# Graph attention block followed by a relational attention block

A Trainium2 kernel in Tile, and a series of changes to it. Each change is traced through the code, then its result is given.

The fast path handles the batch in NG groups of two graphs, and each call of `turn` interleaves attention for group `y_`, the first hidden layer of group `x_` and the projections of group `z`. TensorE products collect in six PSUM `bank` slots plus one `po` and one `zo` slot, and VectorE and ScalarE move them into tagged SBUF tiles with one to four slots. The two feed-forward layers use a seven-product block scheme, in `hidden_seven` and `HiddenOut`, whose accumulators are carried from one product to the next. Data dependencies become semaphore waits, and `tc.manual_schedule` keeps chosen engines in written order inside a turn. Checks collected along the way decide at run time whether `general_path` must recompute the result.

## The inputs

The reference program's inputs, by name, type and shape:

~~~text
x: float32 [64, 256, 256]
adj: int32 [64, 256, 256]
L0_gnn_W1: float32 [256, 256]
L0_gnn_a1: float32 [512, 1]
L0_gnn_W2: float32 [256, 256]
L0_gnn_a2: float32 [512, 1]
L0_gnn_w_ff1: float32 [256, 1024]
L0_gnn_b_ff1: float32 [1024]
L0_gnn_w_ff2: float32 [1024, 256]
L0_gnn_b_ff2: float32 [256]
L0_gnn_g_ln1: float32 [256]
L0_gnn_b_ln1: float32 [256]
L0_gnn_g_ln2: float32 [256]
L0_gnn_b_ln2: float32 [256]
L1_gnn_Wq: float32 [256, 256]
L1_gnn_bq: float32 [256]
L1_gnn_Wk: float32 [256, 256]
L1_gnn_bk: float32 [256]
L1_gnn_Wv: float32 [4, 256, 256]
L1_gnn_bv: float32 [4, 256]
L1_gnn_Wo: float32 [256, 256]
L1_gnn_bo: float32 [256]
L1_gnn_W1: float32 [256, 1024]
L1_gnn_b1: float32 [1024]
L1_gnn_W2: float32 [1024, 256]
L1_gnn_b2: float32 [256]
L1_gnn_g1: float32 [256]
L1_gnn_beta1: float32 [256]
L1_gnn_g2: float32 [256]
L1_gnn_beta2: float32 [256]
~~~

## The kernel

This version passes the check below. Parts that the changes do not touch are left out, as marked.

~~~python
import math
from contextlib import ExitStack
import concourse.bass as bass
import concourse.tile as tile
from concourse import mybir
from concourse.masks import make_identity
from concourse._compat import with_exitstack
F32 = mybir.dt.float32
I32 = mybir.dt.int32
AF = mybir.ActivationFunctionType
ALU = mybir.AluOpType
AX = mybir.AxisListType
PSUM = bass.MemoryType.PSUM
P = 128
NEG = -9000000000000000.0
ALPHA = 0.2
EPS = 1e-05
@with_exitstack
def general_path(
    ctx: ExitStack,
    tc: tile.TileContext,
    x, adj,
# ... lines 23 to 26 left out
):
    nc = tc.nc
    B, N, F = x.shape
    FF = g_wf1.shape[1]
    NR = t_Wv.shape[0]
    H = 8
    DH = F // H
    KB = F // P
    FB = FF // P
    NB = N // P
    G = 2
    T = G * NB
    TN = G * N
    HPB = P // DH
    assert F == 256 and N == 256 and TN == 512 and DH == 32
    const = ctx.enter_context(tc.tile_pool(name="gconst", bufs=1))
    io = ctx.enter_context(tc.tile_pool(name="gio", bufs=2))
    work = ctx.enter_context(tc.tile_pool(name="gwork", bufs=2))
    psum = ctx.enter_context(tc.tile_pool(name="gpsum", bufs=1, space=PSUM))
    ctx.enter_context(nc.allow_non_contiguous_dma(reason="vectors, once"))
    def bank(name):
        return psum.tile([P, 512], F32, tag="g", name=name, bufs=3)
    def load(u):
        xs = io.tile([P, T, F], F32, tag="xs", name="gxs")
        nc.sync.dma_start(xs, x[bass.ds(u * G, G)].rearrange("b (c p) f -> p (b c) f", p=P))
        af = io.tile([P, T, N], F32, tag="af", name="gaf")
        nc.gpsimd.dma_start(af, adj[bass.ds(u * G, G)].rearrange("b (c p) f -> p (b c) f", p=P))
        return xs, af
    ident = const.tile([P, P], F32, name="ident")
    make_identity(nc, ident)
    neg = const.tile([P, 1], F32, name="neg")
    nc.vector.memset(neg, NEG)
    mhalf = const.tile([P, T], F32, name="mhalf")
    nc.vector.memset(mhalf, -0.5)
    def weight(w, name):
        t = const.tile([P, w.shape[0] // P, w.shape[1]], F32, name=name)
        nc.scalar.dma_start(t, w.rearrange("(c p) f -> p c f", p=P))
        return t
    def column(v, name):
        n = v.shape[0] // P
        t = const.tile([P, n], F32, name=name)
        nc.scalar.dma_start(t, v.rearrange("(c p) -> p c", p=P))
        return t
    def row(v, name):
        n = v.shape[0]
        t = const.tile([P, n], F32, name=name)
        nc.scalar.dma_start(t, bass.AP(tensor=v.tensor, offset=v.offset, ap=[[0, P], [1, n]]))
        return t
    def gat_weights(W, a, name):
        we = const.tile([P, KB, F + 1], F32, name=f"{name}we")
        nc.scalar.dma_start(we[:, :, :F], W.rearrange("(c p) f -> p c f", p=P))
        ac = column(a.rearrange("f o -> (f o)"), f"{name}a")
        ar = work.tile([P, 2 * KB, P], F32, tag="v", name=f"{name}ar", bufs=1)
        nc.vector.tensor_copy(ar, ac[:, :, None].to_broadcast([P, 2 * KB, P]))
        wt = work.tile([P, KB, F], F32, tag="h1", name=f"{name}wt", bufs=1)
# ... lines 82 to 86 left out
        wa = const.tile([P, KB, P], F32, name=f"{name}wa")
# ... lines 88 to 106 left out
    wv = const.tile([P, KB, NR, F], F32, name="wv")
# ... lines 108 to 117 left out
    def to_features(src, name, scale=None, shift=None):
        dst = work.tile([P, KB, TN], F32, tag="hT", name=name, bufs=3)
# ... lines 120 to 129 left out
    def adjacency(u, af):
        aT, off = [], []
        for b in range(G):
# ... lines 133 to 137 left out
            a = work.tile([P, NB * N], F32, tag="aT", name=f"aT{u}_{b}", bufs=4)
            nc.scalar.copy(a, ps)
            o = work.tile([P, NB * N], I32, tag="off", name=f"off{u}_{b}", bufs=2)
# ... lines 141 to 144 left out
    def gat_weighted(u, l, hT, weights, off):
# ... lines 146 to 150 left out
        wh = work.tile([P, T, F + 1], F32, tag="wh", name=f"wh{name}")
# ... lines 152 to 157 left out
        s = work.tile([P, T, N], F32, tag="s", name=f"s{name}")
# ... lines 159 to 162 left out
        nm = work.tile([P, T], F32, tag="nm", name=f"nm{name}")
        z = work.tile([P, T], F32, tag="z", name=f"z{name}")
        rz = work.tile([P, T], F32, tag="rz", name=f"rz{name}")
# ... lines 166 to 179 left out
    def add_blocks(u, name, y, res, b, lhs, rhs, n):
        ps = bank(f"{name}{u}_{b}")
        for i in range(NB):
            t = b * NB + i
            for k in range(n):
                nc.tensor.matmul(ps[:, i * F:(i + 1) * F], lhs(t, k), rhs(b, k),
                                 start=(k == 0), stop=(k == n - 1))
        bt = slice(b * NB, (b + 1) * NB)
        nc.vector.tensor_tensor(y[:, bt, :].rearrange("p t f -> p (t f)"), ps,
                                res[:, bt, :].rearrange("p t f -> p (t f)"), ALU.add)
    def normed(u, l, y):
        st = work.tile([P, T, 6], F32, tag="st", name=f"st{u}_{l}")
        mv = work.tile([P, T, 2], F32, tag="mv", name=f"mv{u}_{l}")
        ve = work.tile([P, T], F32, tag="ve", name=f"ve{u}_{l}")
        rs = work.tile([P, T], F32, tag="rs", name=f"rs{u}_{l}")
# ... lines 195 to 203 left out
    def affine(u, l, xn, g, b):
        r = work.tile([P, T, F], F32, tag="res", name=f"res{u}_{l}")
        nc.gpsimd.tensor_mul(r, xn, g[:, None, :].to_broadcast([P, T, F]))
        nc.gpsimd.tensor_add(r, r, b[:, None, :].to_broadcast([P, T, F]))
        return r
    def feed_forward(u, l, hT, wi, bi, func, wo_, res):
        h1 = work.tile([P, FB, TN], F32, tag="h1", name=f"h1{u}_{l}", bufs=1)
# ... lines 211 to 216 left out
        y = work.tile([P, T, F], F32, tag="y", name=f"yf{u}_{l}")
# ... lines 218 to 221 left out
    def attention(u, hT, aT):
        qk = []
        for w, c, name in ((wq, bq, "q"), (wk, bk, "k")):
            d = work.tile([P, KB, TN], F32, tag=name, name=f"{name}{u}", bufs=1)
# ... lines 226 to 233 left out
        v = work.tile([P, T, NR * F], F32, tag="v", name=f"v{u}", bufs=1)
# ... lines 235 to 243 left out
        oT = work.tile([P, KB, TN], F32, tag="oT", name=f"oT{u}", bufs=1)
        isd = 1.0 / math.sqrt(DH)
        def weighted(b, h):
# ... lines 247 to 249 left out
            ps = psum.tile([P, NB, N], F32, tag="s", name=f"sp{n}", bufs=2)
# ... lines 251 to 254 left out
            nm = work.tile([P, 3, NB], F32, tag="hm", name=f"hm{n}", bufs=4)
            nc.vector.tensor_reduce(nm[:, 0, :], ps, AX.X, ALU.max)
            nc.vector.tensor_scalar(nm[:, 0, :], nm[:, 0, :], -isd, None, op0=ALU.mult)
            e = work.tile([P, NB, N], F32, tag="e", name=f"e{n}", bufs=3)
# ... lines 259 to 264 left out
        def applied(b, h, e, po):
            m, a = divmod(h, HPB)
            hp = slice(a * DH, (a + 1) * DH)
            n = f"{u}_{b}_{h}"
            pt = psum.tile([P, NB * N], F32, tag="pt", name=f"pt{n}", bufs=2)
            for j in range(NB):
                for i in range(NB):
                    nc.tensor.transpose(pt[:, j * N + i * P:j * N + (i + 1) * P],
                                        e[:, i, j * P:(j + 1) * P], ident)
            er = work.tile([P, NR, NB * N], F32, tag="er", name=f"er{n}", bufs=2)
            for r in range(NR):
                nc.vector.scalar_tensor_tensor(er[:, r, :], aT[b], float(r), pt,
                                               op0=ALU.is_equal, op1=ALU.mult)
            for r in range(NR):
                for j in range(NB):
                    nc.tensor.matmul(po[hp, m, :],
                                     v[:, b * NB + j, r * F + h * DH:r * F + (h + 1) * DH],
                                     er[:, r, j * N:(j + 1) * N],
                                     start=(r == 0 and j == 0),
                                     stop=(r == NR - 1 and j == NB - 1))
        heads = [(b, h) for b in range(G) for h in range(H)]
        ahead = [weighted(*heads[0]), weighted(*heads[1])]
        for n, (b, h) in enumerate(heads):
            if h == 0:
                po = psum.tile([P, KB, N], F32, tag="o", name=f"po{u}_{b}")
# ... lines 290 to 295 left out
    with tc.For_i(0, B // G, 1) as at:
# ... lines 297 to 301 left out
        hT = work.tile([P, KB, TN], F32, tag="hT", name=f"gT{u}", bufs=3)
# ... lines 303 to 311 left out
        y = work.tile([P, T, F], F32, tag="y", name=f"yg{u}")
# ... lines 313 to 324 left out
        y = work.tile([P, T, F], F32, tag="y", name=f"yo{u}")
# ... lines 326 to 344 left out
):
    nc = tc.nc
    B, N, F = x.shape
    FF = g_wf1.shape[1]
    H = 8
    DH = F // H
    KB = F // P
    FB = FF // P
    NB = N // P
    G = 2
    T = G * NB
    TN = G * N
    NG = B // G
    HPB = P // DH
    WX = F + 4
    WH = F + 2
    assert F == 256 and N == 256 and TN == 512 and DH == 32
    const = ctx.enter_context(tc.tile_pool(name="const", bufs=1))
    io = ctx.enter_context(tc.tile_pool(name="io", bufs=2))
    work = ctx.enter_context(tc.tile_pool(name="work", bufs=2))
    psum = ctx.enter_context(tc.tile_pool(name="psum", bufs=1, space=PSUM))
    ctx.enter_context(nc.allow_non_contiguous_dma(reason="vectors, once"))
    def bank(name):
        return psum.tile([P, 512], F32, tag="g", name=name, bufs=6)
    Q = P // 32
    def load_x(u):
        xq = io.tile([P, KB, TN], F32, tag="xq", name=f"xq{u}", bufs=1)
        xu = x[G * u:G * (u + 1)].rearrange("b (n r) (k q c) -> q k r (b n) c", r=32, k=KB, c=32)
        for q in range(Q):
            for k in range(KB):
                nc.sync.dma_start(xq[q * 32:(q + 1) * 32, k, :].rearrange("r (n c) -> r n c", c=32), xu[q, k])
        g[u].update(xq=xq)
    def load_rows(u):
        y = io.tile([P, T, F], F32, tag="y", name=f"y{u}", bufs=4)
        nc.sync.dma_start(y, x[G * u:G * (u + 1)].rearrange("b (c p) f -> p (b c) f", p=P))
        g[u].update(y=y)
    def load_adjacency(u):
        aq = io.tile([P, T, N], I32, tag="aq", name=f"aq{u}", bufs=1)
# ... lines 383 to 389 left out
    def load_first():
        h1 = work.tile([P, FB, TN], F32, tag="h1", name="first", bufs=1)
        for u in range(2):
            y = io.tile([P, T, F], F32, tag="y", name=f"y{u}", bufs=4)
# ... lines 394 to 397 left out
    ident = const.tile([P, P], F32, name="ident")
    make_identity(nc, ident)
    ones = const.tile([P, DH], F32, name="ones")
    nc.vector.memset(ones, 1.0)
    mhalf = const.tile([P, T], F32, name="mhalf")
    nc.vector.memset(mhalf, -0.5)
    low = const.tile([P, KB * N // 32], F32, name="low")
    nc.gpsimd.memset(low, 0.0)
    lowg = const.tile([P, T], F32, name="lowg")
    nc.gpsimd.memset(lowg, 0.0)
    high = const.tile([P, T], F32, name="high")
    nc.gpsimd.memset(high, 0.0)
    other = const.tile([P, NG], F32, name="other")
    def weight(w, name):
        t = const.tile([P, w.shape[0] // P, w.shape[1]], F32, name=name)
        nc.sync.dma_start(t, w.rearrange("(c p) f -> p c f", p=P))
        return t
    def columns(vs, name, queue, tag):
        ns = [v.shape[0] // P for v in vs]
        rows = work.tile([P, KB, TN], F32, tag=tag, name=f"{name}r", bufs=1)[:, 0, 0:P]
        t = const.tile([P, sum(ns)], F32, name=name)
# ... lines 419 to 427 left out
    def row(v, name, t=None):
        n = v.shape[0]
        if t is None:
            t = const.tile([P, n], F32, name=name)
        nc.sync.dma_start(t, bass.AP(tensor=v.tensor, offset=v.offset, ap=[[0, P], [1, n]]))
        return t
    def gat_weights():
        w1s = work.tile([P, KB, F], F32, tag="hT", name="gw1")
        nc.scalar.dma_start(w1s, g_W1.rearrange("(c p) f -> p c f", p=P))
        w2e = work.tile([P, KB, WX], F32, tag="wh", name="gw2e")
        nc.sync.dma_start(w2e[:, :, :F], g_W2.rearrange("(c p) f -> p c f", p=P))
        a1, a2 = columns([v.rearrange("f o -> (f o)") for v in (g_a1, g_a2)], "ga", nc.scalar, "k")
        def transposed(w, name):
            wt = work.tile([P, KB, F], F32, tag="e", name=f"{name}t")
# ... lines 442 to 455 left out
        we = const.tile([P, KB, WX], F32, name="gwe")
# ... lines 457 to 471 left out
    wv = const.tile([P, KB, 2, F], F32, name="wv")
# ... lines 473 to 479 left out
    def seven(w, name):
        h = FF // 2
        a11, a12, a21, a22 = (w[:, k, o * h:(o + 1) * h] for o in range(2) for k in range(2))
        s1, s2, s4 = (const.tile([P, h], F32, name=f"{name}s{n}") for n in (1, 2, 4))
# ... lines 484 to 488 left out
    def seven_out(w, name):
# ... lines 490 to 492 left out
        t1, t2, t4 = (const.tile([P, FB // 2, h], F32, name=f"{name}t{n}") for n in (1, 2, 4))
# ... lines 494 to 506 left out
    def scaled(w, scale):
        for k in range(KB):
            nc.gpsimd.tensor_scalar(w[:, k], w[:, k], scale[:, k:k + 1], 1.0, op0=ALU.mult, op1=ALU.mult)
# ... lines 510 to 536 left out
    rows = work.tile([P, T, 2 * F], F32, tag="v", name="rows", bufs=1)
    for n, (rb, v) in enumerate(((rb1, g_bf2), (rb2, t_bo), (rb3, t_b2))):
        nc.gpsimd.tensor_add(rb, rb, row(v, None, rows[:, n, :F]))
    mark = {}
    def behind(*names):
        stack = ExitStack()
        for n in names:
            stack.enter_context(tc.issue_after(mark[n].ins))
        return stack
    def to_features(src, name, copies=(nc.scalar.copy, nc.vector.tensor_copy)):
        dst = work.tile([P, KB, TN], F32, tag="hT", name=name)
# ... lines 548 to 553 left out
    def adjacency(u, aq):
        aT = work.tile([P, T, N], I32, tag="aT", name=f"aT{u}")
        nc.vector.transpose(aT.rearrange("p t n -> p (t n)"), aq.rearrange("p t n -> p (t n)"))
        return aT
    def normed_features(u, l, xn, natural=False, queues=(nc.sync,)):
        yt = work.tile([P, Q, KB, T, 32], F32, tag="yt", name=f"yt{u}_{l}", bufs=1)
        for t in range(T):
            mark["transposed"] = nc.vector.transpose(
                yt[:, :, :, t].rearrange("p q k r -> p k q r"),
                xn[:, t].rearrange("p (k q c) -> p k q c", k=KB, c=32))
        if natural:
            hT = work.tile([P, KB, TN], F32, tag="hT", name=f"hT{u}_{l}")
            to = hT.rearrange("c k (t a r) -> c (k t) a r", a=Q, r=32)
            for q in range(Q):
                for a in range(Q):
                    move = nc.gpsimd.tensor_copy if q == a else nc.sync.dma_start
                    move(to[q * 32:(q + 1) * 32, :, a], yt[a * 32:(a + 1) * 32, q].rearrange("c k t r -> c (k t) r"))
            return [hT[:, k] for k in range(KB)]
        hT = work.tile([P, Q, KB, T, 32], F32, tag="hT", name=f"hT{u}_{l}")
        n = 0
        for q in range(Q):
            for a in range(Q):
                to, at = hT[q * 32:(q + 1) * 32, a], yt[a * 32:(a + 1) * 32, q]
                if q == a:
                    nc.gpsimd.tensor_copy(to, at)
                else:
                    mark["placed"] = queues[n % len(queues)].dma_start(to, at)
                    n += 1
        return [hT[:, :, k].rearrange("p a t r -> p t a r") for k in range(KB)]
    def early_first(z):
        d = g[z]
        d["aT"] = work.tile([P, T, N], I32, tag="aT", name=f"aT{z}")
# ... lines 586 to 593 left out
    def checked(u, aq):
        a = aq.rearrange("p t n -> p (t n)")
        nc.vector.scalar_tensor_tensor(a, a, 1.0, a, op0=ALU.subtract, op1=ALU.mult,
                                       accum_out=other[:, u:u + 1])
    def projected(u, hT, blocks, xp):
        if xp is None:
            xp = work.tile([P, T, WX], F32, tag="wh", name=f"xp{u}")
# ... lines 601 to 607 left out
    def score_rows(u, l, wh, c):
        rows = bank(f"rows{u}_{l}")
        for t in range(T):
            nc.tensor.transpose(rows[:, t * P:(t + 1) * P],
                                wh[:, t, c:c + 1].to_broadcast([P, P]), ident)
        return rows
    class Softmax:
        def __init__(s, u, l, wh, rows, c):
            s.u, s.wh, s.rows, s.c = u, wh, rows, c
            s.s = (work.tile([P, T, N], F32, tag="s", name=f"s{u}_{l}", bufs=1) if u > 1 else
                   work.tile([P, 2 * T, N], F32, tag="e", name=f"s{u}_{l}")[:, :T])
            s.z = work.tile([P, T], F32, tag="z", name=f"z{u}_{l}")
        def block(s, b):
            return s.s[:, b * NB:(b + 1) * NB, :].rearrange("p t n -> p (t n)")
        def scores(s, b):
            for t in range(b * NB, (b + 1) * NB):
                nc.scalar.activation(s.s[:, t, :], s.rows[:, b * N:(b + 1) * N], AF.Identity,
                                     bias=s.wh[:, t, s.c:s.c + 1])
            nc.vector.scalar_tensor_tensor(s.block(b), s.block(b), ALPHA, s.block(b), op0=ALU.mult, op1=ALU.max)
        def exp(s, b):
            nc.scalar.activation(s.block(b), s.block(b), AF.Exp)
        def masks(s, b):
            for t in range(b * NB, (b + 1) * NB):
                nc.vector.scalar_tensor_tensor(s.s[:, t, :], s.s[:, t, :], 1.0, g[s.u]["aT"][:, t, :],
                                               op0=ALU.mult, op1=ALU.mult, accum_out=s.z[:, t:t + 1])
        def shares(s):
            nc.vector.reciprocal(s.z, s.z)
            nc.gpsimd.tensor_add(lowg, lowg, s.z)
        def all(s):
            for b in range(G):
                s.scores(b)
                s.exp(b)
                s.masks(b)
            s.shares()
        def scaled(s, w):
            for t in range(T):
                nc.scalar.activation(s.wh[:, t, :w], s.wh[:, t, :w], AF.Copy, scale=s.z[:, t:t + 1])
    def gat_first(u, s, xp, hp=None, blocks=range(T)):
        if hp is None:
            hp = work.tile([P, T, WX], F32, tag="wh", name=f"hp{u}")
# ... lines 648 to 655 left out
    def add_blocks(u, name, y, b, lhs, rhs, n):
        ps = bank(f"{name}{u}_{b}")
        for i in range(NB):
            t = b * NB + i
            for k in range(n):
                nc.tensor.matmul(ps[:, i * F:(i + 1) * F], lhs(t, k), rhs(b, k),
                                 start=(k == 0), stop=(k == n - 1))
        yb = y[:, b * NB:(b + 1) * NB, :].rearrange("p t f -> p (t f)")
        mark["summed"] = nc.vector.tensor_tensor(yb, ps, yb, ALU.add)
    def normed(u, l, y, blocks=range(T)):
        applied_norm(y, *norm(u, l, y, blocks))
    def moments(u, l, y, blocks, mv=None):
        n = f"{u}_{l}_{blocks[0]}"
        st = work.tile([P, T, 6], F32, tag="st", name=f"st{n}", bufs=1)
        if mv is None:
            mv = work.tile([P, T, 2], F32, tag="mv", name=f"mv{n}")
        for t in blocks:
            nc.vector.bn_stats(st[:, t, :], y[:, t, :])
            nc.vector.bn_aggr(mv[:, t, :], st[:, t, :])
        return mv
    def norm(u, l, y, blocks=range(T), mv=None):
        n, t0 = f"{u}_{l}_{blocks[0]}", blocks[0]
        bt = slice(t0, t0 + len(blocks))
        mv = moments(u, l, y, blocks if mv is None else blocks[len(blocks) // 2:], mv)
        rs = work.tile([P, T], F32, tag="rs", name=f"rs{n}")
        nm = work.tile([P, T], F32, tag="nm", name=f"nm{n}")
        nc.gpsimd.tensor_scalar(rs[:, bt], mv[:, bt, 1], EPS, 0.0, op0=ALU.add, op1=ALU.add)
        nc.gpsimd.tensor_tensor(rs[:, bt], rs[:, bt], mhalf[:, bt], ALU.pow)
        if l == 3:
            nc.gpsimd.tensor_add(high[:, bt], high[:, bt], mv[:, bt, 0])
        return blocks, mv, rs, nm
    def applied_norm(y, blocks, mv, rs, nm, part=None, gpsimd=False):
        bt = slice(blocks[0], blocks[0] + len(blocks))
        if part is None or part[0] == blocks[0]:
            nc.vector.scalar_tensor_tensor(nm[:, bt], mv[:, bt, 0], -1.0, rs[:, bt],
                                           op0=ALU.mult, op1=ALU.mult)
        for t in part or blocks:
            if gpsimd:
                nc.gpsimd.tensor_scalar(y[:, t, :], y[:, t, :], rs[:, t:t + 1], nm[:, t:t + 1],
                                        op0=ALU.mult, op1=ALU.add)
                continue
            mark["normed"] = nc.scalar.activation(y[:, t, :], y[:, t, :], AF.Identity,
                                                  bias=nm[:, t:t + 1], scale=rs[:, t:t + 1])
    def affine(y, g_, b_):
        times(y, g_)
        plus(y, b_)
    def times(y, g_):
        nc.vector.tensor_mul(y, y, g_[:, None, :].to_broadcast(list(y.shape)))
    def plus(y, b_):
        nc.vector.tensor_add(y, y, b_[:, None, :].to_broadcast(list(y.shape)))
    def hidden_seven(u, l, hT, w, bi, func, d, tt):
        a11, a12, a22, s1, s2, s3, s4 = w
        quarter = [[hT[k][:, b * NB:(b + 1) * NB] for b in range(G)] for k in range(KB)]
        def moving(n):
            return tt[:, n * N:(n + 1) * N].rearrange("p (t a r) -> p t a r", t=NB, r=32)
        def sub(n, x_, y_):
            nc.vector.tensor_tensor(moving(n), x_, y_, ALU.subtract)
        sub(0, quarter[0][1], quarter[0][0])
        sub(1, quarter[1][1], moving(0))
# ... lines 715 to 718 left out
        def out(h, o, b):
            f = o * FB // 2 + 2 * h
            return d["h1"][:, f:f + 2, b * N:(b + 1) * N]
        def product(ps, h, w_, m, first):
            for i in range(2):
                f = 2 * h + i
                nc.tensor.matmul(ps[:, i * N:(i + 1) * N], w_[:, f * P:(f + 1) * P], m,
                                 start=first and i == 0, stop=True,
                                 skip_group_check=True)
        def pair(ps):
            return ps.rearrange("p (f n) -> p f n", f=2)
        def copied(h, o, b, ps):
            mark["copied"] = nc.scalar.copy(out(h, o, b), pair(ps))
        def added(h, o, b):
            mark["added"] = nc.vector.tensor_tensor(out(h, o, b), pair(one[h]), out(h, o, b), ALU.add)
        def done(h, o, b, ps=None):
            for i in range(2):
                f = o * FB // 2 + 2 * h + i
                y = d["h1"][:, f, b * N:(b + 1) * N]
                nc.scalar.activation(y, y if ps is None else ps[:, i * N:(i + 1) * N], func,
                                     bias=bi[:, f:f + 1])
        def step(name):
# ... lines 741 to 749 left out
            elif n == "5":
                product(two[h], h, s1, moving(0), True)
                copied(h, 1, 1, two[h])
                mark["fifth"] = mark["copied"]
            elif n == "3":
                product(two[h], h, s4, quarter[1][1], False)
# ... lines 756 to 765 left out
            elif n == "s":
                done(h, 1, 1)
            else:
                product(one[h], h, a22, moving(3), False)
                done(h, 1, 0, one[h])
        def steps(names):
            for name in names.split():
                step(name)
        return steps
    class HiddenOut:
        def __init__(s, u, l, y, h1, w, sums):
            K2 = FB // 2
            s.n, s.y, s.w, s.s = f"{l}_{u}", y, w, sums
            s.a = [h1[:, k * K2:(k + 1) * K2, b * N:(b + 1) * N] for b in range(2) for k in range(2)]
            s.ps = {}
        def sums(s, *which):
            a11, a12, a21, a22 = s.a
            s1, s2, s3, s4 = s.s
            for n in which:
                o, x_, y_, op = ((s1, a21, a22, ALU.add), (s2, s1, a11, ALU.subtract),
                                 (s3, a11, a21, ALU.subtract), (s4, a12, s2, ALU.subtract))[n - 1]
                mark["quarters"] = nc.vector.tensor_tensor(o, x_, y_, op)
        def product(s, n):
            b11, b21, b22, t1, t2, t3, t4 = s.w
            K2, F2 = FB // 2, F // 2
            if n in (1, 2, 5):
                s.ps[n] = bank(f"yf{n}_{s.n}")
            for old, new in ((1, 6), (6, 7), (7, 4), (5, 3)):
                if n == new:
                    s.ps[n] = s.ps[old]
            a, w_ = {1: (s.a[0], b11), 2: (s.a[1], b21), 5: (s.s[0], t1), 6: (s.s[1], t2),
                     3: (s.s[3], b22), 7: (s.s[2], t3), 4: (s.a[3], t4)}[n]
            for i in range(NB):
                for k in range(K2):
                    nc.tensor.matmul(s.ps[n][:, i * F2:(i + 1) * F2], a[:, k, i * P:(i + 1) * P], w_[:, k, :],
                                     start=n in (1, 2, 5) and i == 0 and k == 0, stop=True,
                                     skip_group_check=True)
        def add(s, n):
            b, o = {1: (0, 0), 2: (0, 0), 5: (1, 1), 6: (0, 1), 3: (0, 1), 7: (1, 1), 4: (1, 0)}[n]
            F2 = F // 2
            yq = s.y[:, b * NB:(b + 1) * NB, o * F2:(o + 1) * F2]
            mark["out"] = nc.vector.tensor_tensor(yq, s.ps[n][:, :F].rearrange("p (i f) -> p i f", i=NB), yq, ALU.add)
        def __call__(s, *which):
            for n in which:
                s.product(n)
                s.add(n)
    def out_sums(u, l):
        two = [work.tile([P, HPB, NB * N], F32, tag=t, name=f"{t}q{u}_{l}") for t in ("e", "ea")]
        return [t[:, :, i * N:(i + 1) * N] for t in two for i in range(2)]
    def projection(u, hT, name, w, c):
        d = work.tile([P, KB, TN], F32, tag=name, name=f"{name}{u}", bufs=1)
        def step(m):
            ps = bank(f"{name}p{u}_{m}")
            for k in range(KB):
                nc.tensor.matmul(ps, w[:, k, m * P:(m + 1) * P], hT[k],
                                 start=(k == 0), stop=(k == KB - 1))
            nc.scalar.activation(d[:, m, :], ps, AF.Identity, bias=c[:, m:m + 1])
        return d, step
    def values(u, hT, blocks, v=None):
        if v is None:
            v = work.tile([P, T, 2 * F], F32, tag="v", name=f"v{u}", bufs=1)
        wvf = wv.rearrange("p c r f -> p c (r f)")
        for t in blocks:
            ps = bank(f"vp{u}_{t}")
            for k in range(KB):
                nc.tensor.matmul(ps, hT[k][:, t * P:(t + 1) * P], wvf[:, k, :],
                                 start=(k == 0), stop=(k == KB - 1))
            nc.vector.tensor_tensor(v[:, t, :], ps, rbv, ALU.add)
        return v
    isd = 1.0 / math.sqrt(DH)
    def weighted(u, b, m, q, k_, aT):
# ... lines 837 to 844 left out
        e = work.tile([P, HPB, NB * N], F32, tag="e", name=f"e{n}")
        ea = work.tile([P, HPB, NB * N], F32, tag="ea", name=f"ea{n}")
        ab = aT[:, b * NB:(b + 1) * NB, :].rearrange("p t n -> p (t n)")
        for a in range(HPB):
            mark[f"exp{b * KB + m}"] = nc.scalar.activation(e[:, a, :], ps[a], AF.Exp, scale=isd)
        return b, m, ab, e, ea
    def masked(b, m, ab, e, ea, pairs=(0, 2)):
        for a in pairs:
            nc.vector.tensor_tensor(ea[:, a:a + 2, :], e[:, a:a + 2, :],
                                    ab[:, None, :].to_broadcast([P, 2, NB * N]), ALU.mult)
    def node_sums(b, m, ab, e, ea):
        es = work.tile([P, HPB, N], F32, tag="es", name=f"es_{b}_{m}")
        mark[f"summed{b * KB + m}"] = nc.vector.tensor_add(es, e[:, :, 0:N], e[:, :, N:2 * N])
        return e, ea, es
    def applied(b, m, v, e, ea, es, po, zo):
        terms = [(j, v[:, b * NB + j, r * F + m * P:r * F + (m + 1) * P], w)
                 for r, w in ((0, e), (1, ea)) for j in range(NB)]
        for n, (j, vs, w) in enumerate(terms):
            for a in range(HPB):
                hp = slice(a * DH, (a + 1) * DH)
                nc.tensor.matmul(po[hp, m * N:(m + 1) * N], vs[:, hp], w[:, a, j * N:(j + 1) * N],
                                 start=(n == 0), stop=(n == len(terms) - 1))
        for a in range(HPB):
            nc.tensor.matmul(zo[a * DH:(a + 1) * DH, m * N:(m + 1) * N], ones, es[:, a, :],
                             start=True, stop=True)
    def divided(u, b, po, zo, oT):
        rz = work.tile([P, KB * N], F32, tag="s" if u < NG - 1 else "yt", name=f"rz{u}_{b}", bufs=1)
        rq = work.tile([P, KB * N // 32], F32, tag="rq", name=f"rq{u}_{b}")
        nc.vector.transpose(rz, zo)
        nc.vector.reciprocal(rq, rz.rearrange("p (n r) -> p n r", r=32)[:, :, 0])
        nc.gpsimd.tensor_add(low, low, rq)
        nc.vector.transpose(rz.rearrange("p (n r) -> p n r", r=32),
                            rq[:, :, None].to_broadcast([P, KB * N // 32, 32]))
        mark[f"divided{b}"] = nc.vector.tensor_tensor(
            oT[:, :, b * N:(b + 1) * N], po.rearrange("p (m n) -> p m n", m=KB),
            rz.rearrange("p (m n) -> p m n", m=KB), ALU.mult)
    def early(z):
        d = g[z]
        xT = work.tile([P, KB, TN], F32, tag="hT", name=f"xT{z}")
        nc.vector.transpose(xT.rearrange("p k n -> p (k n)"), d["xq"].rearrange("p k n -> p (k n)"))
        d["xT"] = [xT[:, k] for k in range(KB)]
    def early_adjacency(z):
        g[z]["aT"] = adjacency(z, g[z]["aq"])
    def project(z, blocks=range(T)):
        d = g[z]
        d["xp"] = projected(z, d["xT"], blocks, d.get("xp"))
    def first_scores(z):
        d = g[z]
        d["m"] = Softmax(z, 0, d["xp"], score_rows(z, 0, d["xp"], F + 2), F + 3)
    def second_scores(z):
        d = g[z]
        d["m"] = Softmax(z, 1, d["hp"], score_rows(z, 1, d["hp"], F), F + 1)
    def first_softmax(z):
        first_scores(z)
        g[z]["m"].all()
        g[z]["m"].scaled(WH)
    def second_softmax(z):
        second_scores(z)
        g[z]["m"].all()
        g[z]["m"].scaled(F)
    def first_sums(z, blocks=range(T)):
        d = g[z]
        d["hp"] = gat_first(z, d["m"].s, d["xp"], None if blocks[0] == 0 else d["hp"], blocks)
    def second_sums(z):
        d = g[z]
# ... lines 910 to 917 left out
    def out_pieces(u, y, h1):
        if u == NG - 2:
            s = [work.tile([P, T, N], F32, tag="s", name=f"sq{u}", bufs=1),
                 work.tile([P, T, WX], F32, tag="wh", name=f"wq{u}")[:, :, :N]]
            s += [io.tile([P, T, N], F32, tag=t, name=f"sq{u}_{t}", bufs=1) for t in ("xq", "aq")]
        else:
            s = out_sums(u, 1)
        end = HiddenOut(u, 1, y, h1, w2s, s)
        end.sums(1, 2, 4, 3)
        for n, p in enumerate((1, 2, 5, 6, 3, 7, 4)):
            end(p)
            if n in (4, 6):
                finish(u, y, n // 6)
            yield
    def stored(u, y, bt):
        b = slice(G * u + bt.start // NB, G * u + bt.stop // NB)
        nc.sync.dma_start(out[b].rearrange("b (c p) f -> p (b c) f", p=P), y[:, bt, :])
    def finish(u, y, b):
        normed(u, 3, y, range(b * NB, (b + 1) * NB))
        bt = slice(b * NB, (b + 1) * NB)
        affine(y[:, bt, :], rg4, rb4)
        stored(u, y, bt)
    def first_hidden(x_):
        X = g[x_]
        hT = X["hT"]
        if x_ == 0:
            hT = [h.rearrange("p (t a r) -> p t a r", t=T, r=32) for h in hT]
        X["h1"] = work.tile([P, FB, TN], F32, tag="h1", name=f"h1{x_}_0", bufs=1)
        tt = work.tile([P, Q, KB, T, 32], F32, tag="yt", name=f"tt{x_}_0", bufs=1)
        return hidden_seven(x_, 0, hT, wf1s, bf1, AF.Relu, X,
                            tt.rearrange("p q k t r -> p (q k t r)"))
    def piece():
        if left:
            next(left[0], None)
    def turn(y_, x_, z):
        Y, X, Z = (g.get(u) for u in (y_, x_, z))
        hT, y = Y["hT"], Y["y"]
        quads = [(b, m) for b in range(G) for m in range(KB)]
        q, query = projection(y_, hT, "q", wq, bq)
        k_, key = projection(y_, hT, "k", wk, bk)
        oT = q
        acc = [None] * G
        e = {}
        def scores(n):
            e[n] = weighted(y_, *quads[n], q, k_, Y["aT"])
        def masks(n, *pairs):
            masked(*e[n], *pairs)
        def totals(n):
            e[n] = node_sums(*e[n])
        def sums(n):
            b, m = quads[n]
            if m == 0:
                acc[b] = [psum.tile([P, 512], F32, tag=t_, name=f"{t_}{y_}_{b}") for t_ in ("po", "zo")]
            applied(b, m, v, *e.pop(n), *acc[b])
        def shares(b):
            divided(y_, b, *acc[b], oT)
        def out_(b):
            add_blocks(y_, "yop", y, b, lambda t, k: oT[:, k, t * P:(t + 1) * P],
                       lambda b, k: wo[:, k, :], KB)
        def first(names, ends=0):
            if X:
                steps(names)
            else:
                for _ in range(ends):
                    piece()
        order = tc.manual_schedule(engines={getattr(mybir.EngineType, n) for n in
                                            ("PE", "SP", "DVE", "Activation")[:4 if X else 2]})
        with order:
            query(0)
            query(1)
            if X:
                applied_norm(X["y"], *X.pop("n"))
            last = norm(waiting[0][0], 3, waiting[0][1]) if waiting else None
            key(0)
            key(1)
            if X:
                X["hT"] = normed_features(x_, 0, X["y"])
                times(X["y"], rg1)
            scores(0)
            if z + 1 < NG:
                load_x(z + 1)
            if X:
                masks(0)
                totals(0)
            v = values(y_, hT, range(0, T // 2))
            if not X:
                masks(0)
                totals(0)
            if waiting:
                applied_norm(waiting[0][1], *last)
            if X:
                v = values(y_, hT, range(T // 2, T), v)
            steps = first_hidden(x_) if X else None
            scores(1)
            if not X:
                v = values(y_, hT, range(T // 2, T), v)
            if Z:
                early(z)
            masks(1)
            totals(1)
            sums(0)
            first("2a 1a 5a", 1)
            scores(2)
            sums(1)
            if X:
                shares(0)
            first("3a 6a", 1)
            if not X:
                with behind("out"):
                    shares(0)
            masks(2, (0,))
            first("2b 1b")
            masks(2, (2,))
            first("5b 7a 3b ra 6b")
            totals(2)
            first("4a 7b rb")
            if X:
                plus(X["y"], rb1)
            scores(3)
            first("sa sb", 2)
            masks(3)
            totals(3)
            if Z:
                project(z, range(0, T // 2))
            first("4b")
            sums(2)
            sums(3)
            if not Z:
                shares(1)
            if X:
                out = HiddenOut(x_, 0, X["y"], X["h1"], wf2s, out_sums(x_, 0))
                if Z:
                    out.sums(1, 2)
            if Z:
                shares(1)
            out_(0)
            mv = moments(y_, 2, y, range(NB))
            piece()
            if Z:
                project(z, range(T // 2, T))
            if Z:
                early_adjacency(z)
            elif X:
                out.sums(1)
                out(1, 2)
                out.sums(2)
            out_(1)
            piece()
            if Z:
                first_scores(z)
            n = norm(y_, 2, y, mv=mv)
            if Z:
                out(1)
                Z["m"].scores(0)
                Z["m"].scores(1)
                Z["m"].exp(0)
                Z["m"].exp(1)
                out.sums(4)
                out(2, 5)
            elif X:
                out(5)
                out.sums(3)
            applied_norm(y, *n)
            if Z:
                Z["m"].masks(0)
                Z["m"].masks(1)
                Z["m"].shares()
                Z["m"].scaled(WH)
            if X:
                out(6)
                if not Z:
                    out.sums(4)
                if Z:
                    hT = normed_features(y_, 2, y, queues=(nc.sync, nc.scalar))
                    out(3)
                    out.sums(3)
                else:
                    out(7, 3)
            if not Z:
                piece()
                hT = to_features(y, f"h3T{y_}")
                hT = [h.rearrange("p (t a r) -> p t a r", t=T, r=32) for h in hT]
                if not X:
                    affine(y, rg3, rb3)
            if waiting:
                affine(waiting[0][1], rg4, rb4)
                stored(*waiting.pop(), slice(0, T))
            if z + 1 < NG:
                load_rows(z + 1)
# ... lines 1107 to 1115 left out
            tt = work.tile([P, HPB, NB * N], F32, tag="e", name=f"tt{y_}_1")
            second = hidden_seven(y_, 1, hT, w1s, b1, AF.Gelu, Y, tt.rearrange("p a n -> p (a n)"))
            if X:
                out.add(4)
                n = norm(x_, 1, X["y"], mv=n)
            h1 = Y["h1"] = work.tile([P, FB, TN], F32, tag="h1", name=f"h1{y_}_1", bufs=1)
            second("2a 1a 2b 1b")
            second("5a 5b")
            if X:
                applied_norm(X["y"], *n, [0])
            if Z:
                affine(y, rg3, rb3)
            second("3a")
            if X:
                applied_norm(X["y"], *n, [1])
            second("3b")
            if X:
                applied_norm(X["y"], *n, [2, 3], True)
            second("6a 6b ra rb 7a 7b")
            if X and not Z:
                affine(y, rg3, rb3)
            if Z:
                X["hT"] = normed_features(x_, 1, X["y"], natural=True)
            elif X:
                X["hT"] = to_features(X["y"], f"h2T{x_}", (nc.vector.tensor_copy,) * 2)
            second("sa sb 4a 4b")
            if y_ >= NG - 2:
                pieces = out_pieces(y_, y, h1)
                if X:
                    left.append(pieces)
                    affine(X["y"], rg2, rb2)
                else:
                    for _ in pieces:
                        pass
                return
            second_scores(z)
            out = HiddenOut(y_, 1, y, h1, w2s, out_sums(y_, 1))
            out.product(1)
            out.sums(1, 2)
            Z["m"].scores(0)
            out.add(1)
            out.product(5)
            Z["m"].scores(1)
            Z["m"].exp(0)
            Z["m"].exp(1)
            out.add(5)
            out.sums(4, 3)
            out(2)
            Z["m"].masks(0)
            out(6)
            Z["m"].masks(1)
            Z["m"].shares()
            Z["m"].scaled(F)
            out(3)
# ... lines 1170 to 1175 left out
            out(4)
            waiting.append((y_, y))
    waiting = []
    with tc.manual_schedule(engines={mybir.EngineType.PE, mybir.EngineType.SP}):
        for stage in (early_first, project, first_softmax):
            stage(0)
        early_first(1)
        next(fold)
        for stage in (project, first_softmax):
            stage(1)
        first_sums(0)
        next(fold)
        second_softmax(0)
        first_sums(1)
        next(fold)
        second_softmax(1)
        applied_norm(g[0]["y"], *norm(0, 0, g[0]["y"], mv=second_sums(0)))
        next(fold)
        g[0]["hT"] = to_features(g[0]["y"], "h1T0")
        with behind("summed"):
            for u in range(2):
                checked(u, g[u]["aq"])
        affine(g[0]["y"], rg1, rb1)
        load_x(2)
        load_rows(2)
        load_adjacency(2)
        first_hidden(0)("2a 1a 2b 1b 5a 5b 3a 3b 6a ra 6b rb 7a sa 7b sb 4a 4b")
        first = HiddenOut(0, 0, g[0]["y"], g[0]["h1"], wf2s, out_sums(0, 0))
        first.sums(1, 2, 4, 3)
        first(1, 2, 5, 6, 3, 7, 4)
        normed(0, 1, g[0]["y"])
        g[1]["n"] = norm(1, 0, g[1]["y"], mv=second_sums(1))
        g[0]["hT"] = to_features(g[0]["y"], "h2T0")
        affine(g[0]["y"], rg2, rb2)
        next(fold)
        for u in range(NG):
            turn(u, u + 1, u + 2)
    c = work.tile([P, 4], F32, tag="mv", name="checks")
    for n, v in enumerate((low, lowg, high, other)):
        nc.vector.tensor_reduce(c[:, n:n + 1], v, AX.X, ALU.add)
    s = work.tile([P, 1], F32, tag="ve", name="checked")
    nc.vector.tensor_reduce(s, c[:, 0:3], AX.X, ALU.add)
    good = work.tile([P, 2], F32, tag="z", name="good")
    nc.vector.tensor_scalar(good[:, 0:1], s, 1e30, None, op0=ALU.is_le)
# ... lines 1220 to 1225 left out
def tile_gat_layer__then__relational_attention_layer(ctx: ExitStack, tc: tile.TileContext, *args):
    nc = tc.nc
    keep = ctx.enter_context(tc.tile_pool(name="keep", bufs=1))
    bad = keep.tile([1, 1], I32, name="bad")
    narrow_path(tc, *args, bad)
    with tc.If(nc.values_load(bad[0:1, 0:1], min_val=0, max_val=P) > 0):
        general_path(tc, *args)
_INS = [
# ... lines 1234 to 1240 left out
def kernel(**inputs):
# ... lines 1242 to 1246 left out
    for name in _INS:
        a = _np.ascontiguousarray(inputs[name])
        arrays[f"in_{name}_dram"] = a
        args.append(nc.dram_tensor(f"in_{name}_dram", a.shape, mybir.dt.from_np(a.dtype), kind="ExternalInput").ap())
    shape = inputs["x"].shape
    args.append(nc.dram_tensor("out_0_dram", shape, F32, kind="ExternalOutput").ap())
# ... lines 1253 to 1257 left out
~~~

## The check

Each version is built for the chip and then run in the instruction-level simulator with its race detector on. The run must end, and the outputs must be finite and agree with the reference within bounds. A version can fail by a data race (a PSUM bank conflict among them), a semaphore race, a deadlock, NaN or inf, wrong values, a read of memory that it has not written, or a refusal by the build. The simulator fills memory that was never written with NaN and refuses most reads of bytes that still belong to an earlier tile. Tile gives a tile its slot at its first write; tiles of one tag take their slots in the order in which the code first writes them, while other ready work may be reordered; a deadlock over slots is found when the kernel is built.

## Change 1, to the kernel above

~~~diff
--- before.py
+++ after.py
@@ -1016,25 +1016,33 @@
             masks(1)
             totals(1)
             sums(0)
-            first("2a 1a 5a", 1)
-            scores(2)
-            sums(1)
-            if X:
+            if X:
+                scores(2)
+                first("2a 1a 2b")
+                masks(2, (0,))
+                first("5a 6a")
+                masks(2, (2,))
+                first("3a")
+                sums(1)
+                scores(3)
                 shares(0)
-            first("3a 6a", 1)
-            if not X:
+                first("1b ra 5b")
+                totals(2)
+                first("3b 6b 7a 7b rb 4a")
+                plus(X["y"], rb1)
+                first("sa sb")
+            else:
+                piece()
+                scores(2)
+                sums(1)
+                piece()
                 with behind("out"):
                     shares(0)
-            masks(2, (0,))
-            first("2b 1b")
-            masks(2, (2,))
-            first("5b 7a 3b ra 6b")
-            totals(2)
-            first("4a 7b rb")
-            if X:
-                plus(X["y"], rb1)
-            scores(3)
-            first("sa sb", 2)
+                masks(2)
+                totals(2)
+                scores(3)
+                piece()
+                piece()
             masks(3)
             totals(3)
             if Z:
~~~

In turns with `X`, the change re-interleaves `first_hidden`'s steps with attention, issuing 6a before 3a and `scores(3)` before `shares(0)`, and gives turns without `X` their own sequence. Two things are to be checked: whether `scores(3)` finds four free `bank` slots and free `e` and `ea` slots at its new place, and whether the `h1` quarter fed by 3a and 6a is complete when `ra` reads it.

`weighted` takes its exponentials from `ps[a]` for `HPB` = 4 values of `a`, and `bank` has `bufs=6`. Written before `scores(3)` are 2a, 1a, 2b, 5a, 6a and 3a. Open then are `one[0]`, which 4a needs, and the accumulator of 2b, while `two[0]` ends with 3a: 2 + 4 = 6. `sums(0)` and `sums(1)` come earlier, so the two-slot tags `e` and `ea` have room. The first place holds.

`added` stores `pair(one[h])` plus `out(h, o, b)`, so it reads `h1`. Step 3 accumulates into `two[h]`, which `added` cannot take, so `copied` stores it. Steps 3 and 6 of `hidden_seven` go to one quarter, (0, 1): 3a fills it and 6a adds to it.

The diff writes `first("5a 6a")` before `first("3a")`. In `turn(0, 1, 2)` 5a's copy fills quarter (1, 1) only. The `added` of 6a reads quarter (0, 1) in the single `h1` slot, whose bytes still belong to `first_hidden(0)`. That read is refused, and 3a's copy would erase the sum before `ra`.

Verdict: it reads memory that it has not written, or goes out of bounds.

Result: the version read memory that it had not written, or went out of bounds.

~~~text
RuntimeError: Attempt to read data for sbuf tensor h11_0_877 (id: 104) accessed memory that's potentially conflicting with
  - h10_0_560 (line 945, id: 75)
~~~

## Change 2, to the kernel above

~~~diff
--- before.py
+++ after.py
@@ -873,6 +873,7 @@
         nc.vector.transpose(rz, zo)
         nc.vector.reciprocal(rq, rz.rearrange("p (n r) -> p n r", r=32)[:, :, 0])
         nc.gpsimd.tensor_add(low, low, rq)
+        yield
         nc.vector.transpose(rz.rearrange("p (n r) -> p n r", r=32),
                             rq[:, :, None].to_broadcast([P, KB * N // 32, 32]))
         mark[f"divided{b}"] = nc.vector.tensor_tensor(
@@ -970,7 +971,7 @@
                 acc[b] = [psum.tile([P, 512], F32, tag=t_, name=f"{t_}{y_}_{b}") for t_ in ("po", "zo")]
             applied(b, m, v, *e.pop(n), *acc[b])
         def shares(b):
-            divided(y_, b, *acc[b], oT)
+            return divided(y_, b, *acc[b], oT)
         def out_(b):
             add_blocks(y_, "yop", y, b, lambda t, k: oT[:, k, t * P:(t + 1) * P],
                        lambda b, k: wo[:, k, :], KB)
@@ -993,6 +994,7 @@
             if X:
                 X["hT"] = normed_features(x_, 0, X["y"])
                 times(X["y"], rg1)
+                nc.gpsimd.dma_start(X["y"], rb1[:, None, :].to_broadcast([P, T, F]), accum_op=ALU.add)
             scores(0)
             if z + 1 < NG:
                 load_x(z + 1)
@@ -1011,45 +1013,60 @@
             scores(1)
             if not X:
                 v = values(y_, hT, range(T // 2, T), v)
-            if Z:
-                early(z)
             masks(1)
-            totals(1)
+            if not X:
+                totals(1)
             sums(0)
-            first("2a 1a 5a", 1)
-            scores(2)
-            sums(1)
-            if X:
-                shares(0)
-            first("3a 6a", 1)
-            if not X:
+            if X:
+                scores(2)
+                first("2a 1a")
+                totals(1)
+                first("2b")
+                masks(2, (0,))
+                first("5a 6a")
+                masks(2, (2,))
+                first("3a")
+                sums(1)
+                scores(3)
+                first("5b")
+                totals(2)
+                if Z:
+                    early(z)
+                first("7a 1b")
+                divide = shares(0)
+                next(divide)
+                first("ra 3b 6b")
+                next(divide, None)
+                first("4a 7b")
+                if Z:
+                    project(z, range(0, T // 2))
+                first("rb")
+                first("sa sb")
+            else:
+                piece()
+                scores(2)
+                sums(1)
+                piece()
                 with behind("out"):
-                    shares(0)
-            masks(2, (0,))
-            first("2b 1b")
-            masks(2, (2,))
-            first("5b 7a 3b ra 6b")
-            totals(2)
-            first("4a 7b rb")
-            if X:
-                plus(X["y"], rb1)
-            scores(3)
-            first("sa sb", 2)
+                    for _ in shares(0):
+                        pass
+                masks(2)
+                totals(2)
+                scores(3)
+                piece()
+                piece()
             masks(3)
             totals(3)
-            if Z:
-                project(z, range(0, T // 2))
             first("4b")
             sums(2)
             sums(3)
-            if not Z:
-                shares(1)
             if X:
                 out = HiddenOut(x_, 0, X["y"], X["h1"], wf2s, out_sums(x_, 0))
-                if Z:
-                    out.sums(1, 2)
+                out.sums(1)
+            for _ in shares(1):
+                pass
             if Z:
-                shares(1)
+                out.sums(2)
             out_(0)
             mv = moments(y_, 2, y, range(NB))
             piece()
@@ -1058,7 +1075,6 @@
             if Z:
                 early_adjacency(z)
             elif X:
-                out.sums(1)
                 out(1, 2)
                 out.sums(2)
             out_(1)
~~~

The change reorders the `X` turn's steps, splits `divided` with a `yield`, moves `early(z)` and `project` later and earlier respectively, and adds `rb1` by an accumulating DMA. Two things are to be checked: whether the `h1` quarter fed by 3a and 6a is right with 6a written first, and whether `load_x(z + 1)` can still wait for `early(z)` to release `xq`.

`added(h, o, b)` writes `pair(one[h])` plus the old `out(h, o, b)`, so its target must already be filled. Step 3 accumulates into `two[h]`, which `added` never takes, so it reaches `h1` through `copied`. In `hidden_seven`, products 3 and 6 both feed quarter (0, 1), 6 from the accumulator of product 1. The copy of 3a must therefore come before the add of 6a.

The diff writes `first("5a 6a")`, then `first("3a")`. The tag `h1` has `bufs=1`. In `turn(0, 1, 2)` the tile of `first_hidden(1)` has taken that slot, and 5a fills quarter (1, 1). The add of 6a reads quarter (0, 1), which the new tile has not written and whose bytes still belong to the tile of `first_hidden(0)`. The check refuses this read.

`load_x(z + 1)` waits on SP for the single `xq` slot, which the transpose in `early(z)` frees. `early(z)` needs an `hT` slot, freed by `values` before `scores(1)`. No `nc.sync` line stands between the two, so this place holds.

Verdict: it reads memory that it has not written, or goes out of bounds.

Result: the version read memory that it had not written, or went out of bounds.

~~~text
RuntimeError: Attempt to read data for sbuf tensor h11_0_878 (id: 104) accessed memory that's potentially conflicting with
  - h10_0_560 (line 946, id: 75)
~~~

## Change 3, to the kernel above

~~~diff
--- before.py
+++ after.py
@@ -993,6 +993,7 @@
             if X:
                 X["hT"] = normed_features(x_, 0, X["y"])
                 times(X["y"], rg1)
+                nc.gpsimd.dma_start(X["y"], rb1[:, None, :].to_broadcast([P, T, F]), accum_op=ALU.add)
             scores(0)
             if z + 1 < NG:
                 load_x(z + 1)
@@ -1011,45 +1012,54 @@
             scores(1)
             if not X:
                 v = values(y_, hT, range(T // 2, T), v)
-            if Z:
-                early(z)
             masks(1)
-            totals(1)
+            if not X:
+                totals(1)
             sums(0)
-            first("2a 1a 5a", 1)
-            scores(2)
-            sums(1)
-            if X:
+            if X:
+                scores(2)
+                first("2a 1a")
+                totals(1)
+                first("2b")
+                masks(2, (0,))
+                first("5a 6a")
+                masks(2, (2,))
+                first("3a")
+                sums(1)
+                scores(3)
+                first("5b")
+                totals(2)
+                if Z:
+                    early(z)
+                first("7a 1b ra 3b 6b 4a 7b")
                 shares(0)
-            first("3a 6a", 1)
-            if not X:
+                if Z:
+                    project(z, range(0, T // 2))
+                first("rb")
+                first("sa sb")
+            else:
+                piece()
+                scores(2)
+                sums(1)
+                piece()
                 with behind("out"):
                     shares(0)
-            masks(2, (0,))
-            first("2b 1b")
-            masks(2, (2,))
-            first("5b 7a 3b ra 6b")
-            totals(2)
-            first("4a 7b rb")
-            if X:
-                plus(X["y"], rb1)
-            scores(3)
-            first("sa sb", 2)
+                masks(2)
+                totals(2)
+                scores(3)
+                piece()
+                piece()
             masks(3)
             totals(3)
-            if Z:
-                project(z, range(0, T // 2))
             first("4b")
             sums(2)
             sums(3)
-            if not Z:
-                shares(1)
             if X:
                 out = HiddenOut(x_, 0, X["y"], X["h1"], wf2s, out_sums(x_, 0))
-                if Z:
-                    out.sums(1, 2)
+                out.sums(1)
+            shares(1)
             if Z:
-                shares(1)
+                out.sums(2)
             out_(0)
             mv = moments(y_, 2, y, range(NB))
             piece()
@@ -1058,7 +1068,6 @@
             if Z:
                 early_adjacency(z)
             elif X:
-                out.sums(1)
                 out(1, 2)
                 out.sums(2)
             out_(1)
~~~

The change reorders the `X` turn's hidden steps around attention, moves `early(z)` behind `totals(2)`, and replaces `plus(X["y"], rb1)` by an accumulating DMA. Two things are to be checked: whether the DMA into `X["y"]` is ordered after `times` and before `HiddenOut.add`, and whether the `h1` quarter fed by 3a and 6a is right with 6a written first.

`times(X["y"], rg1)` writes the tile on DVE. The next line issues the GpSimd DMA with `accum_op=ALU.add` on the same tile, and `HiddenOut.add` later reads and writes slices of it. The Trainium skill's page on DMA lets accumulation run from GpSimd and asks for a wait around other accesses of those bytes. All three accesses name one tile, so tracked dependencies supply the waits, and `plus` is gone, so `rb1` is added once. The first place holds.

`added` computes `pair(one[h])` plus `out(h, o, b)` into `out(h, o, b)`. Step 3 accumulates into `two[h]`, which `added` does not take, so it is stored by `copied`. Steps 3 and 6 of `hidden_seven` both go to quarter (0, 1), so 3a must fill it first.

Here `first("5a 6a")` stands before `first("3a")`. In `turn(0, 1, 2)` 5a has written only quarter (1, 1) of the new tile. The add of 6a reads quarter (0, 1) of the one `h1` slot, which still holds bytes of `first_hidden(0)`, and the read is refused.

Verdict: it reads memory that it has not written, or goes out of bounds.

Result: the version read memory that it had not written, or went out of bounds.

~~~text
RuntimeError: Attempt to read data for sbuf tensor h11_0_878 (id: 104) accessed memory that's potentially conflicting with
  - h10_0_560 (line 945, id: 75)
~~~

## Change 4, to the kernel above

~~~diff
--- before.py
+++ after.py
@@ -981,7 +981,7 @@
                 for _ in range(ends):
                     piece()
         order = tc.manual_schedule(engines={getattr(mybir.EngineType, n) for n in
-                                            ("PE", "SP", "DVE", "Activation")[:4 if X else 2]})
+                                            ("PE", "SP", "DVE", "Activation")[:4 if X else 3]})
         with order:
             query(0)
             query(1)
~~~

The change adds DVE to the engines that `tc.manual_schedule` keeps in written order in the turn without `X`. Two things are to be checked: whether every slot that a DVE instruction of that turn needs is released by work written before it, and whether the edge from `behind("out")` agrees with the written DVE order around `shares(0)`.

Only the turn with `y_` = NG - 1 has no `X`. `ea` and `es` have two slots: `masks(2)` and `totals(2)` follow `sums(0)`, and `masks(3)` and `totals(3)` follow `sums(1)`. `rz` takes the single `yt` slot, and `shares(1)` stands after all of `shares(0)`. The pieces' `s`, `wh`, `xq` and `aq` tiles replace tiles of earlier turns. `mv` has two slots, held by `moments(y_, 2, y, range(NB))` and the fifth piece's `finish`; the seventh piece takes a third after `applied_norm(y, *n)`. Seven `piece()` calls (1 + 1 + 2 + 1 + 1 + 1) precede the first write of the next `h1`.

Each of these waits points to earlier written work, so the written order can be run. The first place holds.

The `piece()` in `first("3a 6a", 1)` is the second one and runs `end(2)`, whose `add` sets `mark["out"]` to a DVE instruction. `with behind("out")` is the next statement. The edge goes from that add to `shares(0)`, and written DVE order has the same direction, so no circle forms.

Verdict: it passes the check.

Result: the version passed the check.

## Change 5, to the kernel above

~~~diff
--- before.py
+++ after.py
@@ -873,6 +873,7 @@
         nc.vector.transpose(rz, zo)
         nc.vector.reciprocal(rq, rz.rearrange("p (n r) -> p n r", r=32)[:, :, 0])
         nc.gpsimd.tensor_add(low, low, rq)
+        yield
         nc.vector.transpose(rz.rearrange("p (n r) -> p n r", r=32),
                             rq[:, :, None].to_broadcast([P, KB * N // 32, 32]))
         mark[f"divided{b}"] = nc.vector.tensor_tensor(
@@ -970,7 +971,7 @@
                 acc[b] = [psum.tile([P, 512], F32, tag=t_, name=f"{t_}{y_}_{b}") for t_ in ("po", "zo")]
             applied(b, m, v, *e.pop(n), *acc[b])
         def shares(b):
-            divided(y_, b, *acc[b], oT)
+            return divided(y_, b, *acc[b], oT)
         def out_(b):
             add_blocks(y_, "yop", y, b, lambda t, k: oT[:, k, t * P:(t + 1) * P],
                        lambda b, k: wo[:, k, :], KB)
@@ -993,6 +994,7 @@
             if X:
                 X["hT"] = normed_features(x_, 0, X["y"])
                 times(X["y"], rg1)
+                nc.gpsimd.dma_start(X["y"], rb1[:, None, :].to_broadcast([P, T, F]), accum_op=ALU.add)
             scores(0)
             if z + 1 < NG:
                 load_x(z + 1)
@@ -1006,39 +1008,56 @@
             if waiting:
                 applied_norm(waiting[0][1], *last)
             if X:
-                v = values(y_, hT, range(T // 2, T), v)
+                v = values(y_, hT, range(T // 2, T - 1), v)
             steps = first_hidden(x_) if X else None
             scores(1)
             if not X:
                 v = values(y_, hT, range(T // 2, T), v)
-            if Z:
-                early(z)
             masks(1)
-            totals(1)
+            if not X:
+                totals(1)
             sums(0)
-            first("2a 1a 5a", 1)
-            scores(2)
-            sums(1)
-            if X:
-                shares(0)
-            first("3a 6a", 1)
-            if not X:
+            if X:
+                scores(2)
+                first("2a 1a")
+                totals(1)
+                first("2b")
+                masks(2, (0,))
+                first("5a")
+                v = values(y_, hT, range(T - 1, T), v)
+                first("3a 6a")
+                masks(2, (2,))
+                sums(1)
+                scores(3)
+                first("5b")
+                totals(2)
+                if Z:
+                    early(z)
+                first("7a 1b")
+                divide = shares(0)
+                next(divide)
+                first("ra 3b 6b")
+                next(divide, None)
+                first("4a 7b")
+                if Z:
+                    project(z, range(0, T // 2))
+                first("rb")
+                first("sa sb")
+            else:
+                piece()
+                scores(2)
+                sums(1)
+                piece()
                 with behind("out"):
-                    shares(0)
-            masks(2, (0,))
-            first("2b 1b")
-            masks(2, (2,))
-            first("5b 7a 3b ra 6b")
-            totals(2)
-            first("4a 7b rb")
-            if X:
-                plus(X["y"], rb1)
-            scores(3)
-            first("sa sb", 2)
+                    for _ in shares(0):
+                        pass
+                masks(2)
+                totals(2)
+                scores(3)
+                piece()
+                piece()
             masks(3)
             totals(3)
-            if Z:
-                project(z, range(0, T // 2))
             first("4b")
             sums(2)
             sums(3)
~~~

The change turns `divided` into a generator, returns it from `shares`, reorders the `X` turn's steps, delays the last `values` block, and adds `rb1` by an accumulating DMA. Two things are to be checked: whether `v`'s block `T - 1` is written before `sums(2)` reads it, and whether every `shares` call is run to its end so that both halves of `oT` are written.

`values` fills `v` in the turn with `X` by `range(0, T // 2)`, `range(T // 2, T - 1)` and `range(T - 1, T)`, that is blocks 0 and 1, then 2, then 3. The third call is written between `first("5a")` and `first("3a 6a")`. `applied` reads `v[:, b * NB + j, ...]`, so `sums(2)`, with b = 1, reads blocks 2 and 3 and is written later. The first place holds.

`divided` now contains `yield`, so calling it runs nothing, and `shares` returns the generator. `shares(0)` is advanced twice with `X` and looped over without it. The two lines `shares(1)`, under `if not Z:` and `if Z:`, are unchanged: they build a generator and drop it.

So in every turn the multiply into `oT[:, :, N:2 * N]` is never issued. `oT = q`, and `projection` wrote all `TN` columns of `q`, so those bytes are finite queries. `out_(1)` multiplies them by `wo` and adds them to `y`. The second graph of each group gets queries in place of attention.

Verdict: it gives wrong values.

Result: the version gave wrong values.

~~~text
output 0 (64, 256, 256): relative error 5.124e-01 (under 2e-2 is asked for); farthest at (59, 120, 252): -1.62449049949646 for 1.9190566539764404
~~~

## Change 6, to the kernel above

~~~diff
--- before.py
+++ after.py
@@ -873,6 +873,7 @@
         nc.vector.transpose(rz, zo)
         nc.vector.reciprocal(rq, rz.rearrange("p (n r) -> p n r", r=32)[:, :, 0])
         nc.gpsimd.tensor_add(low, low, rq)
+        yield
         nc.vector.transpose(rz.rearrange("p (n r) -> p n r", r=32),
                             rq[:, :, None].to_broadcast([P, KB * N // 32, 32]))
         mark[f"divided{b}"] = nc.vector.tensor_tensor(
@@ -970,7 +971,7 @@
                 acc[b] = [psum.tile([P, 512], F32, tag=t_, name=f"{t_}{y_}_{b}") for t_ in ("po", "zo")]
             applied(b, m, v, *e.pop(n), *acc[b])
         def shares(b):
-            divided(y_, b, *acc[b], oT)
+            return divided(y_, b, *acc[b], oT)
         def out_(b):
             add_blocks(y_, "yop", y, b, lambda t, k: oT[:, k, t * P:(t + 1) * P],
                        lambda b, k: wo[:, k, :], KB)
@@ -993,6 +994,7 @@
             if X:
                 X["hT"] = normed_features(x_, 0, X["y"])
                 times(X["y"], rg1)
+                nc.gpsimd.dma_start(X["y"], rb1[:, None, :].to_broadcast([P, T, F]), accum_op=ALU.add)
             scores(0)
             if z + 1 < NG:
                 load_x(z + 1)
@@ -1006,35 +1008,53 @@
             if waiting:
                 applied_norm(waiting[0][1], *last)
             if X:
-                v = values(y_, hT, range(T // 2, T), v)
+                v = values(y_, hT, range(T // 2, T - 1), v)
             steps = first_hidden(x_) if X else None
             scores(1)
             if not X:
                 v = values(y_, hT, range(T // 2, T), v)
-            if Z:
-                early(z)
             masks(1)
-            totals(1)
+            if not X:
+                totals(1)
             sums(0)
-            first("2a 1a 5a", 1)
-            scores(2)
-            sums(1)
-            if X:
-                shares(0)
-            first("3a 6a", 1)
-            if not X:
+            if X:
+                scores(2)
+                first("2a 1a")
+                totals(1)
+                first("2b")
+                masks(2, (0,))
+                first("5a")
+                v = values(y_, hT, range(T - 1, T), v)
+                first("3a 6a")
+                masks(2, (2,))
+                sums(1)
+                scores(3)
+                first("5b")
+                totals(2)
+                if Z:
+                    early(z)
+                first("7a 1b")
+                divide = shares(0)
+                next(divide)
+                first("ra 3b 6b")
+                next(divide, None)
+                first("4a 7b")
+                if Z:
+                    project(z, range(0, T // 2))
+                first("rb")
+                first("sa sb")
+            else:
+                piece()
+                scores(2)
+                sums(1)
+                piece()
                 with behind("out"):
                     shares(0)
-            masks(2, (0,))
-            first("2b 1b")
-            masks(2, (2,))
-            first("5b 7a 3b ra 6b")
-            totals(2)
-            first("4a 7b rb")
-            if X:
-                plus(X["y"], rb1)
-            scores(3)
-            first("sa sb", 2)
+                masks(2)
+                totals(2)
+                scores(3)
+                piece()
+                piece()
             masks(3)
             totals(3)
             if Z:
@@ -1042,14 +1062,13 @@
             first("4b")
             sums(2)
             sums(3)
-            if not Z:
-                shares(1)
             if X:
                 out = HiddenOut(x_, 0, X["y"], X["h1"], wf2s, out_sums(x_, 0))
+                out.sums(1)
                 if Z:
-                    out.sums(1, 2)
-            if Z:
-                shares(1)
+                    out.sums(2)
+            for _ in shares(1):
+                pass
             out_(0)
             mv = moments(y_, 2, y, range(NB))
             piece()
@@ -1058,7 +1077,6 @@
             if Z:
                 early_adjacency(z)
             elif X:
-                out.sums(1)
                 out(1, 2)
                 out.sums(2)
             out_(1)
~~~

The change makes `divided` a generator that `shares` returns, reorders the `X` turn's steps, delays one `values` block, and writes `project(z, range(0, T // 2))` among the hidden steps. Two things are to be checked: whether every `shares` generator, with or without `X`, is run to its end, and whether `xp` holds the right first blocks after all the `project` calls written.

`divided` holds a `yield`, so `shares(b)` returns a generator that runs only when it is advanced. With `X`, `next(divide)` and `next(divide, None)` finish `shares(0)`, and `for _ in shares(1)` finishes the second in all turns. In the `else` branch the line under `with behind("out"):` is still the bare `shares(0)`. That generator is dropped before its first instruction.

In the turn with `y_` = NG - 1 no instruction therefore writes `oT[:, :, 0:N]` after the projection. `oT = q`, and `projection` filled all `TN` columns, so `out_(0)` multiplies finite query values by `wo` and adds them to `y`. The first graph of the last group comes out wrong, without any unwritten read.

`project(z, range(0, T // 2))` is now written twice, among the hidden steps and after `totals(3)`. Both calls pass the same `d["xT"]`, and the second passes the existing tile through `d.get("xp")`. No line between them changes `xT` or reads `xp`, which `first_scores(z)` reads later. Blocks 0 and 1 come from the same inputs, so the second place holds.

Verdict: it gives wrong values.

Result: the version gave wrong values.

~~~text
output 0 (64, 256, 256): relative error 9.013e-02 (under 2e-2 is asked for); farthest at (62, 85, 252): -2.548099994659424 for 0.6289737224578857
~~~

## Change 7, on top of change 4

~~~diff
--- before.py
+++ after.py
@@ -804,7 +804,7 @@
             b, o = {1: (0, 0), 2: (0, 0), 5: (1, 1), 6: (0, 1), 3: (0, 1), 7: (1, 1), 4: (1, 0)}[n]
             F2 = F // 2
             yq = s.y[:, b * NB:(b + 1) * NB, o * F2:(o + 1) * F2]
-            mark["out"] = nc.vector.tensor_tensor(yq, s.ps[n][:, :F].rearrange("p (i f) -> p i f", i=NB), yq, ALU.add)
+            nc.vector.tensor_tensor(yq, s.ps[n][:, :F].rearrange("p (i f) -> p i f", i=NB), yq, ALU.add)
         def __call__(s, *which):
             for n in which:
                 s.product(n)
@@ -924,7 +924,7 @@
             s = out_sums(u, 1)
         end = HiddenOut(u, 1, y, h1, w2s, s)
         end.sums(1, 2, 4, 3)
-        for n, p in enumerate((1, 2, 5, 6, 3, 7, 4)):
+        for n, p in enumerate((1, 5, 2, 6, 3, 7, 4)):
             end(p)
             if n in (4, 6):
                 finish(u, y, n // 6)
@@ -996,35 +996,25 @@
             scores(0)
             if z + 1 < NG:
                 load_x(z + 1)
-            if X:
-                masks(0)
-                totals(0)
+            masks(0)
+            totals(0)
             v = values(y_, hT, range(0, T // 2))
-            if not X:
-                masks(0)
-                totals(0)
             if waiting:
                 applied_norm(waiting[0][1], *last)
-            if X:
-                v = values(y_, hT, range(T // 2, T), v)
+            v = values(y_, hT, range(T // 2, T), v)
             steps = first_hidden(x_) if X else None
             scores(1)
-            if not X:
-                v = values(y_, hT, range(T // 2, T), v)
             if Z:
                 early(z)
             masks(1)
             totals(1)
+            piece()
             sums(0)
             first("2a 1a 5a", 1)
             scores(2)
             sums(1)
-            if X:
-                shares(0)
+            shares(0)
             first("3a 6a", 1)
-            if not X:
-                with behind("out"):
-                    shares(0)
             masks(2, (0,))
             first("2b 1b")
             masks(2, (2,))
@@ -1062,7 +1052,6 @@
                 out(1, 2)
                 out.sums(2)
             out_(1)
-            piece()
             if Z:
                 first_scores(z)
             n = norm(y_, 2, y, mv=mv)
~~~

The change gives turns with and without `X` one order for `masks`, `values` and `shares(0)`, drops `mark["out"]`, swaps products 2 and 5 in `out_pieces`, and moves a `piece()`. Two things are to be checked: whether all seven pieces are drawn before the last turn's `h1` is first written, and whether six `bank` slots suffice while products 1 and 5 stay open across `scores(2)`.

`left` is filled only at the end of the turn with `y_` = NG - 2, so only the last turn draws pieces. It calls `piece()` once after `totals(1)`, once in `first("2a 1a 5a", 1)`, once in `first("3a 6a", 1)`, twice in `first("sa sb", 2)`, once after `moments` and once under `if not Z:`. That is seven, all ahead of `second("2a 1a 2b 1b")`, which first writes the next `h1`. Product 4, the last reader of the old tile, is in the seventh. At index 4 products 1, 2, 6 and 3 are done, so `finish` finds its first half complete.

`bank` has six slots. The first two pieces open products 1 and 5, the latter held until product 3. `scores(2)` adds four, making six. Product 2 in the third piece takes a slot drained by the exponentials of `scores(2)`, and its own `add` frees it before `scores(3)`: again 2 + 4 = 6.

`behind("out")` is removed together with its mark, so no printed line looks it up.

Verdict: it passes the check.

Result: the version passed the check.

## Change 8, on top of change 7

~~~diff
--- before.py
+++ after.py
@@ -981,7 +981,7 @@
                 for _ in range(ends):
                     piece()
         order = tc.manual_schedule(engines={getattr(mybir.EngineType, n) for n in
-                                            ("PE", "SP", "DVE", "Activation")[:4 if X else 3]})
+                                            ("PE", "SP", "DVE", "Activation")})
         with order:
             query(0)
             query(1)
~~~

The change adds Activation to the engines kept in written order in the turn without `X`, so all turns fix the same four. Two things are to be checked: whether each Activation instruction of that turn, `finish`'s normalization included, waits only on work written before it, and whether the `bank` slots for `scores(2)` and `scores(3)` come free in that written order.

In the last turn Activation's printed stream starts with the query and key biases, the exponentials of `scores(0)` to `scores(3)`, then normalizations. The fifth piece runs product 3 and `finish` for the first half. Its activations read `rs` from GpSimd and `nm` from DVE, both written in `norm` and `applied_norm` just before, and a `y` half completed by the adds of products 1, 2, 6 and 3. `applied_norm(y, *n)` follows `out_(1)` and `norm`, and the seventh piece's `finish` follows product 4. Each of these activations waits on earlier written work, so the first place holds.

`bank` has six slots, and the first two pieces keep products 1 and 5 open. Ahead of `scores(2)` stand the `values` adds and the exponentials of `scores(1)`, which drain the other four slots. Ahead of `scores(3)` stand the exponentials of `scores(2)` and the `add` of product 2 in the third piece. Each time 2 + 4 = 6.

`e` has two slots, freed by `sums(0)` before `scores(2)` and by `sums(1)` before `scores(3)`. Those exponentials can therefore run in written order.

Verdict: it passes the check.

Result: the version passed the check.
